# A change to a kernel

A Trainium2 kernel in raw Bass. Each change is traced through the code before it is run; then its result is given, and at the end why.

## The inputs

From the reference program:

~~~python
kernel_name = 'mk_prb_d1_jaxref_r4_eb16c9'
_drawn_inputs = setup_inputs
def setup_inputs(seed: int=0):
    np.random.seed(seed)
    _w = jnp.asarray
    def _L0_attn_setup():
        import jax, jax.numpy as jnp
        import numpy as np
        D_MODEL = 256
        STATE_DIM = 64
        BATCH = 4
        SEQ_LEN = 1024
        key = jax.random.key(seed)
        k_u, k_B, k_C = jax.random.split(key, 3)
        u = jax.random.normal(k_u, (BATCH, SEQ_LEN, D_MODEL), dtype=jnp.float32)
        log_lambda = jnp.linspace(2.94, 4.6, STATE_DIM, dtype=jnp.float32)
        B_w = jax.random.normal(k_B, (STATE_DIM, D_MODEL), dtype=jnp.float32) / np.sqrt(D_MODEL)
        C_w = jax.random.normal(k_C, (D_MODEL, STATE_DIM), dtype=jnp.float32) / np.sqrt(STATE_DIM)
        D = jnp.ones((D_MODEL,), dtype=jnp.float32)
        return {'u': u, 'log_lambda': log_lambda, 'B_w': B_w, 'C_w': C_w, 'D': D}
    _L0_attn_in = _L0_attn_setup()
    def _L0_ffn_setup():
        import jax, jax.numpy as jnp
        import numpy as np
        B, S, D, E, F = (4, 512, 256, 8, 1024)
        MIN_CAPACITY = 4
        def _make_waff():
            g = D // E
            scale = E / D
            w = np.zeros((E, D), np.float32)
            for i in range(E):
                w[i, i * g:(i + 1) * g] = scale
            return jnp.asarray(w)
        key = jax.random.key(seed)
        ks = jax.random.split(key, 6)
        inputs = jax.random.normal(ks[0], (B, S, D), dtype=jnp.float32)
        W1 = jax.random.normal(ks[1], (E, D, F), dtype=jnp.float32) * (1.0 / np.sqrt(D))
        b1 = jnp.zeros((E, F), dtype=jnp.float32)
        W2 = jax.random.normal(ks[2], (E, F, D), dtype=jnp.float32) * (1.0 / np.sqrt(F))
        b2 = jnp.zeros((E, D), dtype=jnp.float32)
        return {'inputs': inputs, 'waff': _make_waff(), 'W1': W1, 'b1': b1, 'W2': W2, 'b2': b2, 'affinity_threshold': jnp.float32(0.5)}
    _L0_ffn_in = _L0_ffn_setup()
    _d = {'L0_attn_u': _L0_attn_in['u'], 'L0_attn_log_lambda': _L0_attn_in['log_lambda'], 'L0_attn_B_w': _L0_attn_in['B_w'], 'L0_attn_C_w': _L0_attn_in['C_w'], 'L0_attn_D': _L0_attn_in['D'], 'L0_ffn_waff': _L0_ffn_in['waff'], 'L0_ffn_W1': _L0_ffn_in['W1'], 'L0_ffn_b1': _L0_ffn_in['b1'], 'L0_ffn_W2': _L0_ffn_in['W2'], 'L0_ffn_b2': _L0_ffn_in['b2'], 'L0_ffn_affinity_threshold': _L0_ffn_in['affinity_threshold']}
    _x0 = _d['L0_attn_u']
    _d['L0_attn_u'] = jax.random.normal(jax.random.fold_in(jax.random.key(seed), 1), (16, 512, 256), dtype=_x0.dtype)
    del _x0
    return _d
def setup_inputs(seed=0):
    import zlib
    import numpy as np
    out = dict(_drawn_inputs(seed))
    spreads = {'L0_attn_D': (1.0, 0.2), 'L0_ffn_b1': (0.0, 0.302), 'L0_ffn_b2': (0.0, 0.1)}
    factors = {}
    for name, (base, spread) in spreads.items():
        noise = np.random.default_rng([zlib.crc32(name.encode()), seed]).standard_normal(out[name].shape)
        drawn = base * np.exp(spread * noise) if base else spread * noise
        out[name] = jnp.asarray(drawn.astype(out[name].dtype))
    for name, factor in factors.items():
        out[name] = (out[name] * factor).astype(out[name].dtype)
    return out
~~~

## The kernel

This version passes the check below. Parts that the changes do not touch are left out, as marked.

~~~python
import concourse.bass as bass
from concourse import mybir
from contextlib import ExitStack
F32 = mybir.dt.float32
F16 = mybir.dt.float16
I32 = mybir.dt.int32
ACT = mybir.ActivationFunctionType
ALU = mybir.AluOpType
AX = mybir.AxisListType
P = 128
def moe_ssm_kernel(nc, u, log_lambda, B_w, C_w, D_w, waff, W1, b1, W2, b2, threshold, out, xn_dram, base_dram, num_dram):
    B, S, D = u.shape
    N = B_w.shape[0]
    E, _, F = W1.shape
    Q = S // P
    T = B * Q
    TE = T * E
    TOKENS = B * S
    K = D // P
    C = F // P
    W = 2 * P
    NT = TOKENS // W + E - 1
    NS = 2 * NT
    PAIRS = B // 2
    UW = K * F
    NE = N + E
    QD = Q * D
    assert N == 64 and B * E == P and K * F == C * D and PAIRS == E and NT % 2 == 1
    EPS = 1e-5
    XS = 2.0 ** 11
    NEAR = -(2.0 ** -25)
    UNITS = 2 * E
    LATE = 4
    EARLY = UNITS - LATE
    PEEL = 8
    u_v = u.rearrange("b (p q) d -> p b (q d)", q=Q)
    xn_v = xn_dram.rearrange("(b p q) d -> p b (q d)", p=P, q=Q)
    base_v = base_dram.rearrange("(b p q) d -> p b (q d)", p=P, q=Q)
# ... lines 39 to 45 stand in the diff
            return ctx.enter_context(nc.sbuf_tensor(name, [rows, cols], dt))
        def sem(name):
            return ctx.enter_context(nc.semaphore(name))
        def part(t, off, n):
            return t[:, off:off + n]
        area = sb("area", 4 * E * UW // 2)
        ring = sb("ring", 4 * UW)
        work = sb("work", 10 * QD)
        ident = sb("ident", P)
        ones = sb("ones", P)
        iota_f = sb("iota_f", NT + 1)
        iota16 = sb("iota16", P, F16)
        slot_val = sb("slot_val", B)
# ... lines 59 to 65 left out
        lam = sb("lam", 4)
# ... lines 67 to 70 left out
        exps = sb("exps", UNITS, I32)
# ... lines 72 to 75 left out
        wsum = sb("wsum", UNITS + 2)
        wmax = sb("wmax", UNITS)
        scale_w = sb("scale_w", UNITS)
# ... lines 79 to 90 left out
        search, cnt = small[:, 64:72], small[:, 72:80]
# ... lines 92 to 105 left out
        TG = T // 4
        PLANE = TG * NS // 2
        lo16 = part(area, (UNITS - 4) * UW, T * P // 2).bitcast(F16).rearrange("p (t l) -> p t l", l=P)
        plane_at = (UNITS - 2) * UW
        assert T * P // 2 <= 2 * UW and 3 * PLANE <= UW
        raw = [part(ring, n * UW, UW) for n in range(4)]
# ... lines 112 to 114 left out
        g_bc = part(work, 4 * QD, E * D)
        o = 4 * QD + E * D
        a_rows, eq_rows, key_hi, oh, aff, rden = [part(work, o + n * TE, TE) for n in range(6)]
        planes = [part(area, plane_at + n * PLANE, PLANE) for n in range(3)] + [part(work, o + 4 * TE, PLANE)]
        planes = [x.bitcast(F16).rearrange("p (t j) -> p t j", j=NS) for x in planes]
# ... lines 120 to 124 left out
        hi16, low16 = hi_f.bitcast(F16)[:, 0:T], lo_f.bitcast(F16)[:, 0:T]
# ... lines 126 to 130 left out
        scan_e, pos4, gap, pick = [part(work, n * TE, TE) for n in range(4)]
        pos_i, hi_i, lo_i = [part(work, 2 * TE + n * T, T).bitcast(I32) for n in range(3)]
        tcmp = part(work, 3 * TE, NT * E)
        key_i = part(work, 3 * TE, TE).bitcast(I32)
        stats = aff[:, 0:T * 6]
# ... lines 136 to 147 stand in the diff
        o = 3 * UW
        st_b = ring[0:N, o:o + D]
        st_c = ring[:, o + D:o + D + K * N].rearrange("p (k n) -> p k n", k=K)
        st_w = ring[0:E, o + 2 * D:o + 3 * D]
        st_b2 = ring[0:E, o + 3 * D:o + 4 * D]
        watsq = ring[:, o + 4 * D:o + 4 * D + K * E]
        iota_i = ring[:, o + 5 * D:o + 5 * D + P].bitcast(I32)
        st_b1 = ring[0:E * C, o + 6 * D:o + 6 * D + P]
# ... lines 156 to 170 left out
        ps_bu1 = psum("ps_bu1", S)
        ps_y = psum("ps_y", QD)
        ps_num = psum("ps_num", TE)
        ps_g = psum("ps_g", TE)
        ps_bu = [ps_bu0, ps_bu1]
        ps_h = [ps_t[:, 0:512], ps_t[:, 512:1024], ps_y[:, 0:512], ps_y[:, 512:1024]]
        CQ = C // 4
        QW = CQ * W
        ps_x = [ps_num, ps_g]
        ps_o = ps_bu
        s = {n: sem(n) for n in (
            "p_early", "p_late", "consts", "pe_const", "dve_const", "act_const", "lam_exp",
            "x_in0", "x_in1", "x_in2", "x_in3", "x_in4", "x_in5", "x_in6", "x_in7", "x_in8",
            "w_in0", "w_in1", "w_in2", "w_in3", "w_late",
# ... lines 185 to 194 stand in the diff
        def zero_out(i):
            return [ps_g[:, 0:2 * D], ps_t[:, S:S + 2 * D], ps_y[:, 0:2 * D], ps_y[:, 2 * D:4 * D]][i]
# ... lines 197 to 200 left out
        def wait(eng, sm, v):
            if not (isinstance(v, int) and v <= 0):
                eng.wait_ge(sm, v)
        def every_q(x, q):
# ... lines 205 to 210 stand in the diff
            eng.wait_ge(s["xt_ok"], K * (2 * i + 2))
        def home_free(eng, n):
            if n >= EARLY:
# ... lines 214 to 219 left out
        def _(sp):
            def u_in(i):
                sp.dma_start(xu_cols(i).rearrange("p (b c) -> p b c", b=2), u_v[:, 2 * i:2 * i + 2, :]).then_inc(s[f"x_in{i + 1}"], 16)
            def raw_in(n):
                e, w = unit(n)
                if n == 14:
                    sp.wait_ge(s["wsum_ok"], EARLY)
                    sp.wait_ge(s["wscale_ok"], EARLY)
                elif n == 15:
                    sp.wait_ge(base_out[7], 16)
                elif n >= 4:
                    sp.wait_ge(s["wlo_ok"], n - 3)
                    wait(sp, s["g_pe"], n - 4 - E + 1)
                if w == 0:
                    sp.dma_start(raw_at(n).rearrange("p (k f) -> p k f", k=K), w1_v[e]).then_inc(w_in[n % 4], 16)
                else:
                    sp.dma_start(raw_at(n).rearrange("p (c d) -> p c d", c=C), w2_v[e]).then_inc(w_in[n % 4], 16)
            def xn_store(i):
                sp.wait_ge(s["xn_ok"], 2 * i + 2)
                sp.dma_start(xn_v[:, 2 * i:2 * i + 2, :], xn_cols(i).rearrange("p (b c) -> p b c", b=2)).then_inc(xn_out[i], 16)
# ... lines 240 to 255 stand in the diff
            u_in(2)
            raw_in(0)
            u_in(3)
            raw_in(1)
            u_in(4)
            raw_in(2)
# ... lines 262 to 264 left out
            xn_store(0)
            sp.wait_ge(s["pe_const"], 2)
            sp.wait_ge(s["consts"], 2)
# ... lines 268 to 316 stand in the diff
                    sp.wait_ge(s["wlo_ok"], n)
                sp.dma_start(raw_late.rearrange("p (c d) -> p c d", c=C), w2_v[unit(n)[0]]).then_inc(s["w_late"], 16)
        @block.gpsimd
        def _(pool):
            g = nc.gpsimd
            link_n = [0]
            def link(ins):
                link_n[0] += 1
                ins.then_inc(s["r_pool"], 1)
                pool.wait_ge(s["r_pool"], link_n[0])
# ... lines 327 to 330 left out
            g.memset(ones[:], 1.0).then_inc(s["consts"], 1)
# ... lines 332 to 342 left out
            def gate(before):
                wait(pool, s["gates"], before)
                g.tensor_tensor(cnt[:, 5:6], ones[:, 0:1], ones[:, 0:1], ALU.add).then_inc(s["gates"], 1)
            pool.wait_ge(s["p_late"], 4 * 16)
            for b in range(B):
                pool.wait_ge(s["xn_ok"], b + 1)
                wait(pool, s["dx_ok"], 2 * b)
                g.tensor_tensor(dxn.rearrange("p (q d) -> p q d", q=Q), xn_(b).rearrange("p (q d) -> p q d", q=Q),
                                d_bc[:].rearrange("p (a d) -> p a d", a=1).to_broadcast([P, Q, D]),
# ... lines 352 to 362 stand in the diff
                g.tensor_tensor(c_bc[:, :], c_bc[:, :], g_bc[:, e * D:(e + 1) * D], ALU.add).then_inc(s["c_ok"], 1)
# ... lines 364 to 370 left out
            pool.wait_ge(s["idx_ok"], 1)
            bound = pool.to_reg(TOKENS - 1)
            def is_tile(j):
                return not isinstance(j, int) or 0 <= j < NT
            def step(m, r, gate_no):
                t_out, t_base = m - 5, m - 3
                if is_tile(m):
                    wait(pool, s["f_xt"], m - 1)
# ... lines 379 to 383 left out
                    for h in range(2):
                        g.indirect_dma_start(out=xg[r % 2][:, h * D:(h + 1) * D], out_offset=None, in_=xn_dram,
                                             in_offset=bass.IndirectOffsetOnAxis(
                                                 ap=idx_x[:, 2 * r + h:2 * r + h + 1], axis=0),
                                             bounds_check=bound, oob_is_err=False).then_inc(gx[r % 2], 16)
# ... lines 389 to 403 left out
                if is_tile(t_base):
# ... lines 405 to 407 left out
                    for h in range(2):
                        g.indirect_dma_start(out=bg[rb % 2][:, h * D:(h + 1) * D], out_offset=None, in_=base_dram,
                                             in_offset=bass.IndirectOffsetOnAxis(
                                                 ap=idx_b[:, 2 * rb + h:2 * rb + h + 1], axis=0),
                                             bounds_check=bound, oob_is_err=False).then_inc(gb[rb % 2], 16)
# ... lines 413 to 434 left out
        def _(act):
            a = nc.scalar
            act.dma_start(st_b, B_w).then_inc(s["p_early"], 16)
            act.dma_start(st_w, waff).then_inc(s["p_early"], 16)
            act.dma_start(st_c, C_w.rearrange("(k p) n -> p k n", p=P)).then_inc(s["p_early"], 16)
            act.dma_start(lam[0:N, 0:1], log_lambda).then_inc(s["p_early"], 16)
            act.dma_start(d_bc[:, :], D_w.partition_broadcast(P)).then_inc(s["p_late"], 16)
# ... lines 442 to 449 stand in the diff
                a.activation(rstd[:, cols], ve[:, cols], ACT.Sqrt).then_inc(s["std"], 1)
            def normal(b):
                act.wait_ge(s["rstd_ok"], b // 2 + 1)
                for q in range(Q):
                    t = b * Q + q
                    last = a.activation(xn_(b)[:, q * D:(q + 1) * D], xu_(b)[:, q * D:(q + 1) * D], ACT.Identity,
                                        scale=rstd[:, t:t + 1], bias=nmr[:, t:t + 1])
                last.then_inc(s["xn_ok"], 1)
            def turned(b):
                for k in range(K):
                    act.wait_ge(s["xt_ok"], K * b + k + 1)
                    wait(act, s["bu_ok"], b - 1)
                    a.copy(xnt[b % 2][:, k, :], ps_t[:, k * S:(k + 1) * S]).then_inc(s["xt_out"], 1)
            def weight_sum(n):
                act.wait_ge(w_in[n % 4], 16 * (n // 4 + 1))
                wait(act, s["wsum_ok"], n)
# ... lines 466 to 472 stand in the diff
                if i == 0:
                    act.wait_ge(s["g_pe"], E)
                    act.wait_ge(s["wsum_ok"], EARLY + 1)
                a.copy(g_bc[:, 2 * i * D:(2 * i + 2) * D], zero_out(i)).then_inc(s["g_out"], 1)
            deviation(0)
# ... lines 478 to 485 stand in the diff
                if b + 1 < B:
# ... lines 487 to 489 left out
                if b == 1:
                    act.wait_ge(s["b1_ok"], 1)
                    a.activation(small[:, 0:E], ps_g[:, 0:E], ACT.Sqrt).then_inc(s["act_const"], 1)
                    a.activation(gelu_b[:, :], b1t[:, :], ACT.Gelu).then_inc(s["gelu_ok"], 1)
# ... lines 494 to 510 stand in the diff
                chain[0] += 1
                ins.then_inc(s["search"], 1)
                act.wait_ge(s["search"], chain[0])
            def find(keys, digits, found, between):
                for n in range(digits):
                    then(a.activation(signs, keys, ACT.Sign, bias=bias, accum_out=total))
                    then(a.activation(above, total, ACT.Sign, bias=shift))
# ... lines 518 to 535 stand in the diff
                    act.wait_ge(s["f_h"], (j - 1) * 4)
                a.activation(xhi[p].rearrange("p k t -> p (k t)"), ps_x[p][:, 0:K * W], ACT.Copy,
                             scale=XS).then_inc(s["f_xhi"], 1)
            def hidden(j):
                e = act.value_load(tile_expert[0:1, bass.ds(j, 1)], min_val=0, max_val=E - 1)
                for qt in range(4):
# ... lines 542 to 544 left out
                    for c in range(qt * CQ, (qt + 1) * CQ):
# ... lines 546 to 561 stand in the diff
                for p in range(2):
                    step(i * 2 + p, p)
            hidden(NT - 1)
# ... lines 565 to 579 stand in the diff
                    wait(pe, s["xt_out"], K * (b - 1) + k + 1)
                    for q in range(Q):
# ... lines 582 to 587 stand in the diff
                for k in range(K):
                    last = t.matmul(ps_bu[b % 2][0:NE, :], bwk[:, k, :], xnt[b % 2][:, k, :], start=(k == 0), stop=(k == K - 1))
                last.then_inc(s["bu_ok"], 1)
            def routed(b):
                pe.wait_ge(s["scan_ok"], b + 1)
                for q in range(Q):
                    last = t.transpose(ps_num[:, q * P + b * E:q * P + (b + 1) * E], every_q(hs[b % 2][N:NE, :], q),
                                       ident[N:NE, N:NE])
                last.then_inc(s["num_ok"], 1)
            def states_out(b):
                pe.wait_ge(s["scan_ok"], b + 1)
                wait(pe, s["base_ok"], b)
                for q in range(Q):
# ... lines 601 to 622 stand in the diff
            pe.wait_ge(s["xt_out"], K * B)
            for q in range(Q):
                last = t.transpose(every_q(ps_t[:, 0:S], q), aff[:, q * P:(q + 1) * P], ident[:])
            last.then_inc(s["rows_t"], 1)
            pe.wait_ge(s["affsum_ok"], 1)
            t.matmul(ps_t[:, S:S + 1], ones[:], small[:, 16:17], start=True, stop=True).then_inc(s["aff_t"], 1)
# ... lines 629 to 632 left out
            t.matmul(ps_bu1[:, 0:E], ones16[:], rc16[:], start=True, stop=True).then_inc(s["counts_ok"], 1)
            states_out(B - 1)
            def zero_row(e):
                n = E + e
# ... lines 637 to 644 stand in the diff
                    pe.wait_ge(s["base_ok"], B)
                for c in range(C):
                    last = t.matmul(zero_out(e // 2)[:, e % 2 * D:(e % 2 + 1) * D],
                                    gelu_b[:, e * C + c:e * C + c + 1].to_broadcast([P, P]),
# ... lines 649 to 656 stand in the diff
                last.then_inc(s["plane_used"], 1)
# ... lines 658 to 667 left out
            def kept_rows():
                pe.wait_ge(s["kept_ok"], 1)
# ... lines 670 to 676 stand in the diff
                last.then_inc(s["kept_inv"], 1)
# ... lines 678 to 687 left out
            def up(j, p):
# ... lines 689 to 691 left out
                for qt in range(4):
                    if not (isinstance(j, int) and j < 1):
                        pe.wait_ge(s["f_gelu"], (j - 1) * 4 + (1 + qt))
                    for c in range(qt * CQ, (qt + 1) * CQ):
                        dst = ps_h[qt][:, c % CQ * W:(c % CQ + 1) * W]
# ... lines 697 to 703 left out
            def down(j, p):
# ... lines 705 to 708 left out
                if isinstance(j, int) and E - LATE <= j < E:
                    pe.wait_ge(s["wlo_ok"], E + j + 1)
# ... lines 711 to 714 left out
                for h in range(2):
                    for c in range(C):
# ... lines 717 to 720 left out
                        dst = ps_o[p][:, h * D:(h + 1) * D]
# ... lines 722 to 727 left out
            pe.wait_ge(s["idx_ok"], 1)
            pe.wait_ge(s["wlo_ok"], EARLY)
            pe.wait_ge(s["g_out"], 1)
            def step(j, p, k):
                rows_t(j + 1, 1 - p, k + p)
                if isinstance(j, int) and j == 0:
                    pe.wait_ge(s["rows_ok"], 1)
# ... lines 735 to 740 stand in the diff
                if not (isinstance(j, int) and j == 0):
# ... lines 742 to 752 left out
        def _(dve):
            v = nc.vector
            link_n = [0]
            def link(ins):
                link_n[0] += 1
                ins.then_inc(s["dve_chain"], 1)
                dve.wait_ge(s["dve_chain"], link_n[0])
# ... lines 760 to 764 left out
            def moments(b):
                dve.wait_ge(s[f"x_in{b}" if b < 2 else f"x_in{b // 2 + 1}"], 16)
                for q in range(Q):
                    c = (b * Q + q) * 6
                    last = v.bn_stats(stats[:, c:c + 6], xu_(b)[:, q * D:(q + 1) * D])
                return last
            def variance(i):
                c0, c1 = 2 * i * Q, (2 * i + 2) * Q
                for c in range(c0, c1):
                    last = v.bn_aggr(mv[:, 2 * c:2 * c + 2], stats[:, c * 6:(c + 1) * 6])
                link(last)
                v.tensor_scalar(ve[:, c0:c1], mv[:, 2 * c0:2 * c1].rearrange("p (t m) -> p t m", m=2)[:, :, 1],
                                EPS, None, ALU.add).then_inc(s["ve_ok"], 1)
            def rstd_of(i):
                c0, c1 = 2 * i * Q, (2 * i + 2) * Q
                r_, v_, n_ = rstd[:, c0:c1], ve[:, c0:c1], newt[:, c0:c1]
                dve.wait_ge(s["ve_ok"], i + 1)
                dve.wait_ge(s["std"], i + 1)
                link(v.reciprocal(r_, r_))
                link(v.scalar_tensor_tensor(out=n_, in0=r_, scalar=-0.5, in1=r_, op0=ALU.mult, op1=ALU.mult))
                link(v.tensor_tensor(n_, n_, v_, ALU.mult))
                link(v.scalar_tensor_tensor(out=r_, in0=n_, scalar=1.5, in1=r_, op0=ALU.add, op1=ALU.mult))
                v.scalar_tensor_tensor(out=nmr[:, c0:c1], in0=mv[:, 2 * c0:2 * c1].rearrange("p (t m) -> p t m", m=2)[:, :, 0],
                                       scalar=-1.0, in1=r_, op0=ALU.mult, op1=ALU.mult).then_inc(s["rstd_ok"], 1)
            def states(b):
                dve.wait_ge(s["bu_ok"], b + 1)
                wait(dve, s["y_ok"], b - 1)
                v.tensor_tensor_scan(hs[b % 2][0:NE, :], lam_c[0:NE, :].to_broadcast([NE, S]), ps_bu[b % 2][0:NE, :], 0.0,
                                     ALU.mult, ALU.add).then_inc(s["scan_ok"], 1)
            def add_y(b):
# ... lines 795 to 809 stand in the diff
                home_free(dve, n)
                v.scalar_tensor_tensor(out=low(e, w, 0, UW), in0=src, scalar=scale_w[:, n:n + 1], in1=high(e, w, 0, UW),
                                       op0=ALU.mult, op1=ALU.subtract).then_inc(s["wlo_ok"], 1)
            late_order = (14, 12, 13, 15)
            def largest(n):
                dve.wait_ge(w_in[n % 4], 16 * (n // 4 + 1))
                dve.wait_ge(s["wsum_ok"], EARLY + list(late_order).index(n))
                v.tensor_reduce(wsum[:, n:n + 1], raw_at(n), AX.X, ALU.max, apply_absolute_value=True).then_inc(s["wsum_ok"], 1)
# ... lines 818 to 821 left out
            def bt_(x):
                return x.rearrange("p (t a) -> p t a", a=1).to_broadcast([P, T, E])
            def be_(x):
                return x.rearrange("p (a e) -> p a e", a=1).to_broadcast([P, T, E])
# ... lines 826 to 844 stand in the diff
                v.tensor_copy(b1t[:, :], ps_g[:, 384:384 + E * C]).then_inc(s["b1_ok"], 1)
                dve.wait_ge(s["b1_ok"], 1)
                v.tensor_reduce(bmax[:, 0:E], b1t[:, :].rearrange("p (e c) -> p e c", c=C), AX.X, ALU.max,
                                apply_absolute_value=True).then_inc(s["bmax_ok"], 1)
            def w_norms():
                dve.wait_ge(s["act_const"], 1)
                link(v.tensor_scalar(small[:, 8:16], small[:, 0:8], 1e-30, None, ALU.max))
                link(v.reciprocal(small[:, 24:32], small[:, 8:16]))
                v.tensor_tensor(small[:, 32:40], small[:, 24:32], ps_g[:, 0:E], ALU.mult).then_inc(s["dve_const"], 1)
                dve.wait_ge(s["dve_const"], 2)
# ... lines 855 to 869 left out
            def denominators():
# ... lines 871 to 878 stand in the diff
                if b % 2 == 0 and b // 2 + 1 < PAIRS:
                    rstd_of(b // 2 + 1)
                if b + 4 < B:
                    last = moments(b + 4)
# ... lines 883 to 901 stand in the diff
                    norms()
# ... lines 903 to 911 left out
            link(v.tensor_reduce(best, te(pick), AX.X, ALU.max))
            link(v.tensor_tensor(et(oh), be_(small[:, 40:48]), bt_(best), ALU.is_equal))
            link(v.tensor_tensor_scan(scan_e, ones[:, 0:1].to_broadcast([P, TE]), oh, 0.0, ALU.mult, ALU.add))
# ... lines 915 to 921 stand in the diff
            dve.wait_ge(s["exp_ok"], 1)
# ... lines 923 to 939 left out
            v.tensor_copy(key_hi, key_i).then_inc(s["key_hi_ok"], 1)
            dve.wait_ge(s["key_hi_ok"], 1)
            link(v.tensor_scalar(key_i, eq_rows.bitcast(I32), 0xFFFF, None, ALU.bitwise_and))
            link(v.tensor_copy(eq_rows, key_i))
            low_half = eq_rows
# ... lines 945 to 968 left out
            def same(n):
                return iota16[:, 0:n].rearrange("p (a j) -> p a j", a=1).to_broadcast([P, TG, n])
            def places(g):
                def of(x, n):
                    return x[:, g * TG:(g + 1) * TG].rearrange("p (t a) -> p t a", a=1).to_broadcast([P, TG, n])
                if g == 0:
                    xn_free(dve, 7)
# ... lines 976 to 993 stand in the diff
            te_f = mask_slot[:, 0:NT]
            link(v.tensor_reduce(te_f, tc, AX.X, ALU.add))
# ... lines 996 to 1001 left out
            dve.wait_ge(s["plane_used"], 4)
# ... lines 1003 to 1010 left out
            v.tensor_copy(idx_all, iv).then_inc(s["idx_ok"], 1)
# ... lines 1012 to 1014 left out
            def kept():
                dve.wait_ge(s["lo_found"], 1)
# ... lines 1017 to 1031 left out
                v.tensor_tensor(eq_rows, eq_rows, gt, ALU.add).then_inc(s["kept_ok"], 1)
            def kept_places():
# ... lines 1034 to 1038 left out
                dve.wait_ge(s["plane_used"], 4)
# ... lines 1040 to 1044 left out
            def kept_mask():
                dve.wait_ge(s["kept_inv"], 1)
                dve.wait_ge(s["idx_ok"], 1)
                v.tensor_scalar(mask_slot, ps_bu1[:, 0:NS], 0.5, None, ALU.is_ge).then_inc(s["mask_ok"], 1)
            def tile_scales():
# ... lines 1050 to 1052 left out
                v.tensor_scalar(inv_in[:, :].bitcast(I32), tmp_i[:, 0:E], 23, None, ALU.logical_shift_left).then_inc(s["scales_ok"], 1)
                dve.wait_ge(s["scales_ok"], 1)
                link(v.scalar_tensor_tensor(out=small[:, 48:56], in0=inv_in[:, :], scalar=float(D) * 2.0 ** 15 * XS,
# ... lines 1056 to 1062 stand in the diff
                link(v.tensor_scalar(tmp_i[:, 0:E], tmp_i[:, 0:E], 381.0, None, ALU.add))
                link(v.tensor_scalar(tmp_i[:, 0:E], tmp_i[:, 0:E], 1.0, 254.0, ALU.max, ALU.min))
                link(v.tensor_scalar(inv_out[:, :].bitcast(I32), tmp_i[:, 0:E], 23, None, ALU.logical_shift_left))
# ... lines 1066 to 1105 left out
            def step(j, p, k):
# ... lines 1107 to 1109 left out
                if first:
                    kept()
# ... lines 1112 to 1119 stand in the diff
                    dve.wait_ge(s["c_ok"], E)
                if isinstance(j, int) and 2 <= j < 2 + LATE:
                    low_part(EARLY + j - 2, raw_late)
# ... lines 1123 to 1159 left out
~~~

## The check

Each version is built for the chip and then run in the instruction-level simulator with its race detector on. The run must end, and the outputs must be finite and agree with the reference within bounds. A version can fail by a data race, a semaphore race, a deadlock, NaN or inf, wrong values, a read of memory that it has not written, or a refusal by the build. The simulator fills memory that was never written with NaN and refuses most reads of bytes that still belong to an earlier tile.

## Change 1, to the kernel above

~~~diff
--- before.py
+++ after.py
@@ -39,7 +39,6 @@
     out_rows = out.rearrange("b s d -> (b s) d")
     w1_v = W1.rearrange("e (k p) f -> e p k f", p=P)
     w2_v = W2.rearrange("e (c p) d -> e p c d", p=P)
-    bound_rows = num_dram.rearrange("r (n c) -> (r n) c", c=P)
     bmax_rows = num_dram.rearrange("(r m) c -> r (m c)", m=2)[8:9, :]
     with ExitStack() as ctx:
         def sb(name, cols, dt=F32, rows=P):
@@ -136,12 +135,6 @@
         mv, ve, nmr, newt = a_rows[:, 0:2 * T], a_rows[:, 2 * T:3 * T], a_rows[:, 3 * T:4 * T], a_rows[:, 4 * T:5 * T]
         junk = g_bc[:, 0:UW // 2].bitcast(F16)
         b1_all = g_bc[:, UW // 2:UW // 2 + E * P]
-        def wall(n):
-            if n < 6:
-                return part(eq_rows, n % 2 * P, P)
-            if n < EARLY:
-                return part(g_bc, UW // 2 + n % 2 * P, P)
-            return part(ring, 4 * UW - (n % 2 + 1) * P, P)
         raw_late = part(work, 4 * QD + E * D, UW)
         def raw_at(n):
             return {14: g_bc, 15: part(area, (UNITS - 1) * UW, UW)}.get(n, raw[n % 4])
@@ -185,10 +178,10 @@
             "ve_ok", "std", "rstd_ok", "xn_ok", "xt_ok", "xt_out", "bu_ok", "scan_ok", "num_ok", "y_ok", "dx_ok", "base_ok",
             "xn_out0", "xn_out1", "xn_out2", "xn_out3", "xn_out4", "xn_out5", "xn_out6", "xn_out7",
             "base_out0", "base_out1", "base_out2", "base_out3", "base_out4", "base_out5", "base_out6", "base_out7",
-            "wsum_ok", "bound_out", "bound_in", "wscale_ok", "whi_ok", "wlo_ok", "g_pe", "g_out", "c_ok", "b1_ok",
+            "wsum_ok", "bound_ok", "wscale_ok", "whi_ok", "wlo_ok", "g_pe", "g_out", "c_ok", "b1_ok",
             "dve_chain", "r_pool", "bmax_ok", "bmax_out", "bmax_in", "bmax_used", "scales_ok",
             "xnorm_ok", "xroot_ok", "gelu_ok", "aff_ok", "affsum_ok", "rows_t", "aff_t", "rows_ok", "oh_ok", "counts_ok", "exp_ok",
-            "search", "key_hi_ok", "hi_found", "key_lo_ok", "lo_found", "halves_ok", "rows_of_ok", "planes_ok", "plane_used", "idx_ok",
+            "search", "key_hi_ok", "hi_found", "key_lo_ok", "lo_found", "places_ok", "plane_used", "idx_ok",
             "kept_ok", "kept_t", "kept_read", "slots_ok", "kept_inv", "mask_ok",
             "gx0", "gx1", "gb0", "gb1", "sc0", "sc1", "ix", "ib", "gates", "cleared",
             "f_xt", "f_xhi", "f_xlo", "f_h", "f_gelu", "f_hhi", "f_hlo", "f_y", "f_yr", "f_ym", "f_o")}
@@ -205,6 +198,8 @@
             return x.rearrange("n (p q) -> n q p", q=Q)[:, q, :]
         def unit(n):
             return n % E, n // E
+        SUMS = (1, 2, 3, 4, 6, 7, 8, 9, 10, 11, 12, 14)
+        HIGHS = (3, 4, 5, 6, 7, 8, 9, 11, 12, 13, 14, 15)
         def xn_free(eng, i):
             eng.wait_ge(xn_out[i], 16)
             eng.wait_ge(s["dx_ok"], 2 * (2 * i + 2))
@@ -240,16 +235,6 @@
             def base_store(i):
                 sp.wait_ge(s["base_ok"], 2 * i + 2)
                 sp.dma_start(base_v[:, 2 * i:2 * i + 2, :], xu_cols(i).rearrange("p (b c) -> p b c", b=2)).then_inc(base_out[i], 16)
-            def bound(n):
-                sp.wait_ge(s["wsum_ok"], n + 1 if n < EARLY else UNITS)
-                sp.dma_start(bound_rows[n:n + 1, :].rearrange("a (p w) -> (a p) w", w=1), wsum[:, n:n + 1]).then_inc(s["bound_out"], 16)
-                sp.wait_ge(s["bound_out"], 16 * n + 16)
-                wait(sp, s["wscale_ok"], n - 1)
-                if n == 6:
-                    sp.wait_ge(s["bmax_used"], 1)
-                if n >= EARLY:
-                    sp.wait_ge(s["wlo_ok"], EARLY)
-                sp.dma_start(wall(n), bound_rows[n:n + 1, :].rearrange("a c -> (a c)").partition_broadcast(P)).then_inc(s["bound_in"], 16)
             for b in range(2):
                 sp.dma_start(xu_(b), u_v[:, b, :]).then_inc(s[f"x_in{b}"], 16)
             u_in(1)
@@ -268,49 +253,35 @@
             raw_in(3)
             sp.wait_ge(s["bmax_ok"], 1)
             sp.dma_start(bmax_rows.rearrange("a (p e) -> (a p) e", e=E), bmax[:, 0:E]).then_inc(s["bmax_out"], 16)
-            bound(0)
+            xn_store(1)
+            base_store(0)
             sp.wait_ge(s["bmax_out"], 16)
             sp.dma_start(b1_all, bmax_rows.rearrange("a c -> (a c)").partition_broadcast(P)).then_inc(s["bmax_in"], 16)
-            xn_store(1)
-            bound(1)
-            base_store(0)
-            bound(2)
             xn_store(2)
             raw_in(4)
-            bound(3)
+            base_store(1)
             raw_in(5)
-            base_store(1)
             xn_store(3)
             raw_in(6)
-            bound(4)
+            base_store(2)
             raw_in(7)
-            base_store(2)
-            bound(5)
             xn_store(4)
-            bound(6)
             raw_in(8)
             base_store(3)
-            bound(7)
+            raw_in(9)
             xn_store(5)
-            raw_in(9)
             raw_in(10)
             base_store(4)
-            bound(8)
+            xn_store(6)
             raw_in(11)
-            xn_store(6)
-            bound(9)
             base_store(5)
-            bound(10)
             xn_store(7)
-            bound(11)
             base_store(6)
             raw_in(12)
             raw_in(13)
             raw_in(14)
             base_store(7)
             raw_in(15)
-            for n in range(EARLY, UNITS):
-                bound(n)
             sp.wait_ge(s["mask_ok"], 1)
             for n in range(EARLY, UNITS):
                 if n > EARLY:
@@ -352,11 +323,6 @@
                                 ALU.mult).then_inc(s["dx_ok"], 1)
                 pool.wait_ge(s["dx_ok"], 2 * b + 1)
                 g.tensor_tensor(xu_(b), xu_(b), dxn, ALU.add).then_inc(s["dx_ok"], 1)
-            for i in range(4):
-                pool.wait_ge(s["halves_ok"], i + 1)
-                g.tensor_tensor(planes[i], planes[i],
-                                slot_val[:, :].rearrange("p (t a) -> p t a", a=1).to_broadcast([P, TG, NS]),
-                                ALU.mult).then_inc(s["planes_ok"], 1)
             def add_zero_row(e):
                 pool.wait_ge(s["g_out"], e // 2 + 1)
                 wait(pool, s["c_ok"], e)
@@ -442,8 +408,6 @@
             act.dma_start(st_b2, b2).then_inc(s["p_late"], 16)
             act.dma_start(st_b1, b1.rearrange("e (c p) -> (e c) p", p=P)).then_inc(s["p_late"], 16)
             act.dma_start(thr_bc[:, :], threshold.partition_broadcast(P)).then_inc(s["p_late"], 16)
-            act.wait_ge(s["p_early"], 4 * 16)
-            a.activation(lam[0:N, 1:2], lam[0:N, 0:1], ACT.Exp, scale=-1.0).then_inc(s["lam_exp"], 1)
             def deviation(i):
                 cols = slice(2 * i * Q, (2 * i + 2) * Q)
                 act.wait_ge(s["ve_ok"], i + 1)
@@ -466,7 +430,7 @@
                 a.activation(junk, raw_at(n), ACT.Abs, accum_out=wsum[:, n:n + 1]).then_inc(s["wsum_ok"], 1)
             def high_part(n, src):
                 e, w = unit(n)
-                act.wait_ge(s["wscale_ok"], n + 1)
+                act.wait_ge(s["wscale_ok"], min(n, EARLY) + 1)
                 home_free(act, n)
                 a.activation(high(e, w, 0, UW), src, ACT.Copy, scale=scale_w[:, n:n + 1]).then_inc(s["whi_ok"], 1)
             def zero_rows(i):
@@ -478,8 +442,8 @@
             normal(0)
             normal(1)
             turned(0)
-            sums = {1: [0], 2: [1], 3: [2], 4: [3], 6: [4], 7: [5], 8: [6], 9: [7], 11: [8], 12: [9], 13: [10], 14: [11]}
-            highs = {3: [0], 4: [1], 5: [2], 6: [3], 8: [4], 9: [5], 10: [6], 11: [7], 13: [8], 14: [9], 15: [10]}
+            act.wait_ge(s["p_early"], 4 * 16)
+            a.activation(lam[0:N, 1:2], lam[0:N, 0:1], ACT.Exp, scale=-1.0).then_inc(s["lam_exp"], 1)
             for b in range(B):
                 if b % 2 == 0 and b // 2 + 1 < PAIRS:
                     deviation(b // 2 + 1)
@@ -494,17 +458,16 @@
                 if b == 13:
                     act.wait_ge(s["xnorm_ok"], 1)
                     a.activation(sq0, xnorm, ACT.Sqrt).then_inc(s["xroot_ok"], 1)
-                for n in highs.get(b, []):
-                    high_part(n, raw_at(n))
-                for n in sums.get(b, []):
-                    weight_sum(n)
+                if b in HIGHS:
+                    high_part(HIGHS.index(b), raw_at(HIGHS.index(b)))
+                if b in SUMS:
+                    weight_sum(SUMS.index(b))
             act.wait_ge(s["aff_ok"], 1)
             a.activation(signs, aff, ACT.Copy, accum_out=small[:, 16:17]).then_inc(s["affsum_ok"], 1)
             act.wait_ge(s["rows_t"], 1)
             a.copy(a_rows, ps_t[:, 0:S]).then_inc(s["rows_ok"], 1)
             act.wait_ge(s["aff_t"], 1)
             a.activation(small[:, 20:21], ps_t[:, S:S + 1], ACT.Exp, scale=-1.0 / (TOKENS * E), bias=thr_bc[:, :]).then_inc(s["exp_ok"], 1)
-            high_part(11, raw[3])
             bias, total, above, shift = [search[:, n:n + 1] for n in range(4)]
             chain = [0]
             def then(ins):
@@ -518,18 +481,15 @@
                     last = a.activation(bias, above, ACT.Identity, scale=-(2.0 ** (digits - 2 - n)), bias=bias)
                     if n < digits - 1:
                         then(last)
-                        between(n)
+                        if between:
+                            between(n)
                 last.then_inc(found, 1)
-            def first_half(n):
-                pass
             def second_half(n):
-                if n == 7:
+                if n == 8:
                     for i in range(E // 2):
                         zero_rows(i)
-            act.wait_ge(s["key_hi_ok"], 1)
-            find(key_hi, 14, s["hi_found"], first_half)
-            act.wait_ge(s["key_lo_ok"], 1)
-            find(key_hi, 16, s["lo_found"], second_half)
+                if n == 10:
+                    split_x(0, 0)
             def split_x(j, p):
                 act.wait_ge(s["f_xt"], j + 1)
                 if not (isinstance(j, int) and j < 2):
@@ -546,16 +506,18 @@
                         ins = a.activation(h32[:, c * W:(c + 1) * W], ps_h[qt][:, c % CQ * W:(c % CQ + 1) * W], ACT.Gelu,
                                            bias=b1t[:, bass.ds(e * C + c, 1)], scale=inv_in[:, bass.ds(e, 1)])
                     ins.then_inc(s["f_gelu"], 1)
-            act.wait_ge(s["idx_ok"], 1)
-            act.wait_ge(s["scales_ok"], 1)
             def step(j, p):
                 split_x(j + 1, 1 - p)
                 hidden(j)
                 if isinstance(j, int) and 2 <= j < 2 + LATE:
                     act.wait_ge(s["w_late"], 16 * (j - 1))
                     high_part(EARLY + j - 2, raw_late)
-            split_x(0, 0)
+            act.wait_ge(s["key_hi_ok"], 1)
+            find(key_hi, 14, s["hi_found"], None)
+            act.wait_ge(s["key_lo_ok"], 1)
+            find(key_hi, 16, s["lo_found"], second_half)
             act.wait_ge(s["wsum_ok"], UNITS)
+            act.wait_ge(s["scales_ok"], 1)
             for j in range(PEEL):
                 step(j, j % 2)
             with act.Fori(PEEL // 2, NT // 2) as i:
@@ -565,15 +527,7 @@
         @block.tensor
         def _(pe):
             t = nc.tensor
-            pe.wait_ge(s["p_early"], 4 * 16)
             pe.wait_ge(s["consts"], 1)
-            for k in range(K):
-                t.transpose(ps_bu1[:, k * N:(k + 1) * N], st_b[:, k * P:(k + 1) * P], ident[0:N, 0:N])
-            for k in range(K):
-                t.transpose(ps_bu1[0:N, 128 + k * P:128 + (k + 1) * P], st_c[:, k, :], ident[:])
-            for k in range(K):
-                last = t.transpose(ps_bu1[:, 384 + k * E:384 + (k + 1) * E], st_w[:, k * P:(k + 1) * P], ident[0:E, 0:E])
-            last.then_inc(s["pe_const"], 1)
             def turn(b):
                 pe.wait_ge(s["xn_ok"], b + 1)
                 for k in range(K):
@@ -582,6 +536,15 @@
                         last = t.transpose(every_q(ps_t[:, k * S:(k + 1) * S], q),
                                            xn_(b)[:, q * D + k * P:q * D + (k + 1) * P], ident[:])
                     last.then_inc(s["xt_ok"], 1)
+            turn(0)
+            pe.wait_ge(s["p_early"], 4 * 16)
+            for k in range(K):
+                t.transpose(ps_bu1[:, k * N:(k + 1) * N], st_b[:, k * P:(k + 1) * P], ident[0:N, 0:N])
+            for k in range(K):
+                t.transpose(ps_bu1[0:N, 128 + k * P:128 + (k + 1) * P], st_c[:, k, :], ident[:])
+            for k in range(K):
+                last = t.transpose(ps_bu1[:, 384 + k * E:384 + (k + 1) * E], st_w[:, k * P:(k + 1) * P], ident[0:E, 0:E])
+            last.then_inc(s["pe_const"], 1)
             def states_in(b):
                 pe.wait_ge(s["xt_out"], K * (b + 1))
                 wait(pe, s["scan_ok"], b - 1)
@@ -601,22 +564,32 @@
                     last = t.matmul(ps_y[:, q * D:(q + 1) * D], every_q(hs[b % 2][0:N, :], q), ct[0:N, :],
                                     start=True, stop=True)
                 last.then_inc(s["y_ok"], 1)
-            turn(0)
-            pe.wait_ge(s["p_late"], 4 * 16)
+            def constants():
+                pe.wait_ge(s["p_late"], 4 * 16)
+                t.matmul(ps_g[:, 128:128 + D], ones[0:E, :], st_b2, start=True, stop=True)
+                t.transpose(ps_g[:, 384:384 + E * C], st_b1, ident[0:E * C, 0:E * C])
+                for k in range(K):
+                    last = t.matmul(ps_g[:, 0:E], ones[:], watsq[:, k * E:(k + 1) * E], start=(k == 0), stop=(k == K - 1))
+                last.then_inc(s["pe_const"], 1)
+            def bound(n, dst):
+                return t.matmul(dst, wsum[:, n:n + 1].to_broadcast([P, P]), ident[:], start=True, stop=True)
             pe.wait_ge(s["dve_const"], 1)
-            t.matmul(ps_g[:, 128:128 + D], ones[0:E, :], st_b2, start=True, stop=True)
-            t.transpose(ps_g[:, 384:384 + E * C], st_b1, ident[0:E * C, 0:E * C])
-            for k in range(K):
-                last = t.matmul(ps_g[:, 0:E], ones[:], watsq[:, k * E:(k + 1) * E], start=(k == 0), stop=(k == K - 1))
-            last.then_inc(s["pe_const"], 1)
             for b in range(B):
                 if b + 1 < B:
                     turn(b + 1)
                 states_in(b)
+                if b == 0:
+                    constants()
                 if b > 0:
                     routed(b - 1)
                     if b < B - 1:
                         states_out(b - 1)
+                if b - 1 in SUMS:
+                    n = SUMS.index(b - 1)
+                    pe.wait_ge(s["wsum_ok"], n + 1)
+                    pe.wait_ge(s["dve_const"], 2)
+                    wait(pe, s["wscale_ok"], n)
+                    bound(n, ps_g[:, 0:P]).then_inc(s["bound_ok"], 1)
             routed(B - 1)
             states_out(B - 2)
             pe.wait_ge(s["aff_ok"], 1)
@@ -637,8 +610,7 @@
                 pe.wait_ge(w_in[n % 4], 16 * (n // 4 + 1))
                 if e == 0:
                     pe.wait_ge(s["gelu_ok"], 1)
-                    pe.wait_ge(s["act_const"], 1)
-                    pe.wait_ge(s["dve_const"], 2)
+                    pe.wait_ge(s["wscale_ok"], EARLY)
                 if e == 2:
                     pe.wait_ge(s["exp_ok"], 1)
                 if e == 4:
@@ -649,8 +621,7 @@
                                     raw_at(n)[:, c * D:(c + 1) * D], start=(c == 0), stop=(c == C - 1))
                 last.then_inc(s["g_pe"], 1)
             def tokens_of(g):
-                pe.wait_ge(s["rows_of_ok"], g + 1)
-                pe.wait_ge(s["planes_ok"], g + 1)
+                pe.wait_ge(s["places_ok"], g + 1)
                 for i in range(TG):
                     last = t.matmul(ps_num[:, g * NS:(g + 1) * NS], lo16[:, g * TG + i, :], planes[g][:, i, :],
                                     start=(i == 0), stop=(i == TG - 1))
@@ -670,7 +641,13 @@
                 for q in range(Q):
                     last = t.transpose(ps_bu0[:, q * P:(q + 1) * P], every_q(eq_rows, q), ident[:])
                 last.then_inc(s["kept_t"], 1)
+            def late_bounds():
+                pe.wait_ge(s["wsum_ok"], UNITS)
+                for n in range(EARLY, UNITS):
+                    last = bound(n, ps_bu1[:, (n - EARLY) * P:(n - EARLY + 1) * P])
+                last.then_inc(s["bound_ok"], 1)
             def kept_slots():
+                pe.wait_ge(s["wscale_ok"], EARLY + 1)
                 pe.wait_ge(s["slots_ok"], 1)
                 for i in range(T):
                     last = t.matmul(ps_bu1[:, 0:NS], lo16[:, i, :], planes[i // TG][:, i % TG, :], start=(i == 0), stop=(i == T - 1))
@@ -735,6 +712,7 @@
                     pe.wait_ge(s["g_out"], PAIRS // 2)
                 up(j, p)
                 if isinstance(j, int) and j == 0:
+                    late_bounds()
                     kept_rows()
                 if isinstance(j, int) and j == 1:
                     kept_slots()
@@ -795,15 +773,20 @@
                 dve.wait_ge(s["y_ok"], b + 1)
                 dve.wait_ge(s["dx_ok"], 2 * b + 2)
                 v.tensor_tensor(xu_(b), ps_y[:, :], xu_(b), ALU.add).then_inc(s["base_ok"], 1)
-            def weight_scales(n):
-                dve.wait_ge(s["bound_in"], 16 * n + 16)
-                m, ex = wmax[:, n:n + 1], exps[:, n:n + 1]
-                link(v.tensor_reduce(m, wall(n), AX.X, ALU.max))
+            def scale_from(n, count, sums):
+                m, ex = wmax[:, n:n + count], exps[:, n:n + count]
+                link(v.tensor_reduce(m, sums.rearrange("p (n c) -> p n c", c=P), AX.X, ALU.max))
                 link(v.tensor_scalar(ex, m.bitcast(I32), 23, None, ALU.logical_shift_right))
                 link(v.tensor_scalar(ex, ex, -1.0, 268.0, ALU.mult, ALU.add))
                 link(v.tensor_scalar(ex, ex, 250.0, 4.0, ALU.min, ALU.max))
-                v.tensor_scalar(scale_w[:, n:n + 1].bitcast(I32), ex, 23, None,
+                v.tensor_scalar(scale_w[:, n:n + count].bitcast(I32), ex, 23, None,
                                 ALU.logical_shift_left).then_inc(s["wscale_ok"], 1)
+            def weight_scales(n):
+                dve.wait_ge(s["bound_ok"], n + 1)
+                scale_from(n, 1, ps_g[:, 0:P])
+            def late_scales():
+                dve.wait_ge(s["bound_ok"], EARLY + 1)
+                scale_from(EARLY, LATE, ps_bu1[:, 0:LATE * P])
             def low_part(n, src):
                 e, w = unit(n)
                 dve.wait_ge(s["whi_ok"], n + 1)
@@ -826,19 +809,19 @@
             moments(0)
             link(moments(1))
             variance(0)
+            rstd_of(0)
+            moments(2)
+            link(moments(3))
+            variance(1)
             dve.wait_ge(s["pe_const"], 1)
             v.tensor_copy(bwk[:, :, 0:N], ps_bu1[:, 0:K * N].rearrange("p (k n) -> p k n", k=K))
             v.tensor_copy(ct[0:N, :], ps_bu1[0:N, 128:128 + D])
             link(v.tensor_copy(bwk[:, :, N:NE], ps_bu1[:, 384:384 + K * E].rearrange("p (k n) -> p k n", k=K)))
             v.tensor_tensor(watsq.rearrange("p (k n) -> p k n", k=K), bwk[:, :, N:NE], bwk[:, :, N:NE], ALU.mult).then_inc(s["dve_const"], 1)
-            rstd_of(0)
             dve.wait_ge(s["lam_exp"], 1)
             dve.wait_ge(s["consts"], 1)
             link(v.tensor_scalar(lam[0:N, 2:3], lam[0:N, 1:2], 1.0, None, ALU.add))
             link(v.reciprocal(lam[0:N, 3:4], lam[0:N, 2:3]))
-            moments(2)
-            link(moments(3))
-            variance(1)
             def setup():
                 dve.wait_ge(s["pe_const"], 2)
                 v.tensor_copy(c_bc[:, :], ps_g[:, 128:128 + D])
@@ -871,8 +854,6 @@
                 link(v.tensor_tensor(te(den), bt_(xnorm), be_(wnorm[:, :]), ALU.mult))
                 link(v.tensor_scalar(den, den, 1e-9, None, ALU.add))
                 link(v.reciprocal(rden, den))
-            lows = {4: [0], 5: [1], 6: [2], 7: [3], 9: [4], 10: [5], 11: [6], 12: [7], 14: [8], 15: [9]}
-            scales = {3: [0], 4: [1], 5: [2], 6: [3], 8: [4], 9: [5], 10: [6], 11: [7], 13: [8], 14: [9], 15: [10]}
             for b in range(B):
                 if b > 1:
                     add_y(b - 2)
@@ -883,19 +864,19 @@
                     if b % 2 == 1:
                         link(last)
                         variance((b + 3) // 2)
-                for n in scales.get(b, []):
-                    weight_scales(n)
                 if b == 13:
                     link(v.memset(cnt[:, 0:1], 0.0))
                     square_norms()
                 states(b)
-                for n in lows.get(b, []):
-                    low_part(n, raw_at(n))
+                if b - 1 in SUMS:
+                    weight_scales(SUMS.index(b - 1))
+                if b - 1 in HIGHS and HIGHS.index(b - 1) < 10:
+                    low_part(HIGHS.index(b - 1), raw_at(HIGHS.index(b - 1)))
                 if b == 0:
                     setup()
-                if b == 3:
+                if b == 1:
                     w_norms()
-                if b == 4:
+                if b == 8:
                     dve.wait_ge(s["bmax_in"], 16)
                     v.tensor_reduce(bmax[:, E:2 * E], b1_all.rearrange("a (p e) -> a e p", e=E), AX.X, ALU.max).then_inc(s["bmax_used"], 1)
                 if b == 14:
@@ -915,7 +896,6 @@
             so_far = scan_e.rearrange("p (e t) -> p e t", e=E)[:, :, T - 1]
             v.tensor_copy(rc16[:], so_far).then_inc(s["oh_ok"], 1)
             add_y(B - 2)
-            weight_scales(11)
             dve.wait_ge(s["rows_ok"], 1)
             cap = small[:, 21:22]
             link(v.tensor_scalar(eq_rows, a_rows, 0.0, 0.0, ALU.is_ge, ALU.add, accum_out=cnt[:, 2:3]))
@@ -976,18 +956,23 @@
                 if g == 3:
                     dve.wait_ge(s["rows_t"], 1)
                     dve.wait_ge(s["affsum_ok"], 1)
-                v.tensor_tensor(planes[g], same(NS), of(hi16, NS), ALU.is_equal).then_inc(s["halves_ok"], 1)
+                link(v.tensor_tensor(planes[g], same(NS), of(hi16, NS), ALU.is_equal))
                 if g == 0:
                     xn_free(dve, 6)
                     dve.wait_ge(base_out[6], 16)
-                v.tensor_tensor(lo16[:, g * TG:(g + 1) * TG, :], same(P), of(low16, P), ALU.is_equal).then_inc(s["rows_of_ok"], 1)
+                v.tensor_tensor(lo16[:, g * TG:(g + 1) * TG, :], same(P), of(low16, P), ALU.is_equal)
+                v.tensor_tensor(planes[g], planes[g], slot_val[:, :].rearrange("p (t a) -> p t a", a=1).to_broadcast([P, TG, NS]),
+                                ALU.mult).then_inc(s["places_ok"], 1)
+            def second_digits():
+                dve.wait_ge(s["hi_found"], 1)
+                v.tensor_scalar(search[:, 4:5], search[:, 0:1], -1.0, None, ALU.mult)
+                link(v.tensor_scalar(key_hi, key_hi, search[:, 0:1], 2.0 ** 17, ALU.add, ALU.mult))
+                v.memset(search[:, 0:1], -(2.0 ** 15 - 0.5))
+                v.tensor_tensor(key_hi, key_hi, low_half, ALU.add).then_inc(s["key_lo_ok"], 1)
             for g in range(4):
                 places(g)
-            dve.wait_ge(s["hi_found"], 1)
-            v.tensor_scalar(search[:, 4:5], search[:, 0:1], -1.0, None, ALU.mult)
-            link(v.tensor_scalar(key_hi, key_hi, search[:, 0:1], 2.0 ** 17, ALU.add, ALU.mult))
-            v.memset(search[:, 0:1], -(2.0 ** 15 - 0.5))
-            v.tensor_tensor(key_hi, key_hi, low_half, ALU.add).then_inc(s["key_lo_ok"], 1)
+                if g == 2:
+                    second_digits()
             tc = tcmp.rearrange("p (j e) -> p j e", e=E)
             link(v.tensor_tensor(tc, iota_f[:, 0:NT].rearrange("p (j a) -> p j a", a=1).to_broadcast([P, NT, E]),
                                  t_incl.rearrange("p (a e) -> p a e", a=1).to_broadcast([P, NT, E]), ALU.is_ge))
@@ -1056,7 +1041,7 @@
                                             in1=bmax[:, E:2 * E], op0=ALU.mult, op1=ALU.add))
                 power_of_two(h_scale[:, :], small[:, 48:56], E, exp_h[:, :])
             def out_scales():
-                dve.wait_ge(s["wscale_ok"], UNITS)
+                dve.wait_ge(s["wscale_ok"], EARLY + 1)
                 ex_out = exps[:, E:2 * E]
                 link(v.scalar_tensor_tensor(out=tmp_i[:, 0:E], in0=ex_out, scalar=-1.0, in1=exp_h[:, :],
                                             op0=ALU.mult, op1=ALU.subtract))
@@ -1112,8 +1097,7 @@
                 h_parts(j, p)
                 if first:
                     kept_places()
-                    for n in range(EARLY, UNITS):
-                        weight_scales(n)
+                    late_scales()
                 if second:
                     kept_mask()
                     out_scales()
~~~

### Trace

1. Hunks in diff order.
- `bound_rows`, `wall` and SP's `bound(n)` go. These were the DRAM broadcasts of the `wsum` columns.
- The semaphore list drops `bound_out`, `bound_in`, `halves_ok`, `rows_of_ok` and `planes_ok`, and gains `bound_ok` and `places_ok`.
- `SUMS` and `HIGHS` replace the dicts on ACT and DVE, and the SP order is thinned and reordered.
- Pool loses the multiply of `planes` by `slot_val`.
- ACT: the `lam` Exp moves behind `turned(0)`, `high_part(11)` moves into the loop, and `split_x(0, 0)` moves inside the second `find`.
- PE: `turn(0)` comes first, `constants()` runs at b = 0, `bound` writes `ps_g[:, 0:P]`, `late_bounds` writes `ps_bu1`, and the waits of `zero_row`, `tokens_of` and `kept_slots` change.
- DVE: `rstd_of(0)` and `variance(1)` move up, `scale_from` reads PSUM, `w_norms` moves to b = 1 and the bmax read to b = 8. `places` multiplies by itself, `second_digits` follows group 2, and `late_scales` makes one increment for four units.

2. Sizes: Q=4, T=64, TE=512, K=2, C=8, UW=2048, NT=39, NS=78, UNITS=16, EARLY=12, LATE=4, TG=16. `SUMS` and `HIGHS` hold 12 entries each, so every early unit is named once.

3. Is the start acyclic? PE's `turn(0)` waits `xn_ok` 1. ACT's `normal(0)` waits `rstd_ok` 1. DVE now runs `rstd_of(0)` before `dve.wait_ge(s["pe_const"], 1)`, and it needs only `std` 1 from `deviation(0)`, the first ACT work. `turned(0)` then gets `xt_ok` 1 and 2. PE goes on to `pe_const`, ACT to `lam_exp`, and DVE takes both. With the old DVE order this would have locked; the move of `rstd_of(0)` closes it.

4. `ps_bu1` holds the constants, and b = 1 writes it in `states_in(1)`. PE waits `dve_const` 1 before its loop, which follows the copies out of `ps_bu1`. `constants()` at b = 0 reads `watsq`, also covered by `dve_const` 1, and `p_late` covers the staged biases. `raw_in(3)` overwrites that ring quarter only after `pe_const` 2.

5. Does `bound` compute the right thing? `wsum[:, n:n+1].to_broadcast([P, P])` is lhsT and `ident` is rhs, so out[m, c] = sum over k of wsum[k]·ident[k, c] = wsum[c] in every row. The max over c is what `wall` gave. A broadcast stationary operand already stands in `gelu_b[...].to_broadcast([P, P])`. The reduce has one PSUM input and an SBUF output. Shapes are [P,1,128] to [P,1] early, and [P,4,128] to [P,4] late.

6. Bank `ps_g`, first trip: `bound(0)` runs at PE b = 2 and waits `wsum_ok` 1 (ACT b = 1), `dve_const` 2 and `wscale_ok` 0. `dve_const` 2 comes from the operation of `w_norms` at DVE b = 1 that reads `ps_g[:, 0:E]`. It follows the copies of `c_bc` and `b1t` on the same FIFO engine, and follows ACT's Sqrt through `act_const`. Next trips: `bound(n)` waits `wscale_ok` n, which follows the read of n−1. Last: `bound(11)` at b = 15. `zero_row(0)` writes `ps_g` after `wscale_ok` 12, so its dropped `act_const` and `dve_const` waits are implied. The Trainium skill's PSUM page makes same-bank access by two engines an error; these waits order every pair.

7. Does ACT, PE or DVE wait on itself? `high_part(n)` at ACT b = HIGHS[n] needs DVE's `weight_scales(n)` at b = SUMS[n]+1. The pairs (ACT, DVE) are (3,2), (4,3), (5,4), (6,5), (7,7), (8,8), (9,9), (11,10), (12,11), (13,12), (14,13), (15,15).

The equal ones are the suspects. At b = 8, DVE needs `std` 6 only if `rstd_of(5)` is met, and `deviation(5)` is at the head of ACT b = 8. `states(8)` needs `bu_ok` 9 from `turned(8)`. The printed `turned` waits and PE's `turn(b + 1)` fit a `turned(b + 1)` in iteration b ahead of `high_part`; those exact lines are left out, but they are unchanged. `bound(5)` needs `wsum_ok` 6 from ACT b = 7. At b = 15, `bound(11)` needs ACT b = 14 only. No cycle shows.

8. SP's queue is in order, so each wait there can hold later loads.
- `base_store(0)` needs `base_ok` 2, from `add_y(1)` at DVE b = 3.
- The `bmax_in` copy now follows it, and DVE reads it at b = 8, which is later. At the old place, b = 4, this would also have held.
- `raw_in(4)` needs `wlo_ok` 1 (DVE b = 4) and is used by ACT b = 6.
- `raw_in(5)` needs `base_ok` 4 and `wlo_ok` 2 (DVE b = 5), for ACT b = 7.
- `raw_in(8)` needs `wlo_ok` 5 (DVE b = 8), for ACT b = 10.
- `raw_in(10)` needs `wlo_ok` 7 (DVE b = 10), for ACT b = 12.
- `raw_in(11)` needs `base_ok` 10 (DVE b = 11) and `wlo_ok` 8 (DVE b = 12), for ACT b = 14.

DVE b depends on ACT at most b−1 for low parts and on ACT b for the deviation, so all are reachable.

9. The body of `home_free` for early units is left out. If homes share `area` with the x pairs, as `xn_free(dve, 6)` with `base_out[6]` for `lo16` suggests, odd n would need `base_out[n // 2]`. Then n = 3 at ACT b = 6 needs `base_ok` 4 (DVE b = 5), n = 5 at ACT b = 8 needs `base_ok` 6 (DVE b = 7), and n = 11 at ACT b = 15 needs `base_ok` 12 (DVE b = 13). SP has reached those stores under step 8.

10. `low_part` in the loop covers 0 to 9, at DVE b = HIGHS[n]+1, the last at b = 14. Units 10 and 11 were outside the old dict too, so their calls stand in lines left out. `high_part(11)` now runs earlier, which only relaxes them.

11. Pool used to multiply `planes`; now DVE writes `planes[g]`, links, writes `lo16`, and multiplies in place with `places_ok`. The link orders the read after the write. `lo16` completes before the next FIFO operation's increment. Who writes `slot_val`? That line is left out; a setup write on Pool would precede Pool's `dx_ok`, on which DVE's `add_y` has waited by then. PE's `tokens_of` waits `places_ok` g+1, four increments for four groups.

12. `second_digits` after group 2 waits `hi_found`. ACT's first `find` needs only `key_hi_ok`, already given. `places(3)` waits `rows_t` and `affsum_ok`, both older. The moved body touches `search` and `key_hi`, which places does not write by any printed line.

13. `split_x(0, 0)` at n = 10 waits `f_xt` 1. PE reaches its first row transposes after `idx_ok`, `wlo_ok` 12 and `g_out` 1. `zero_rows` at n = 8 gives all four `g_out`, which also frees Pool's `add_zero_row`. `idx_ok` comes from DVE code before `kept()`, the one that waits `lo_found`. So `find` does not wait on itself, provided the low parts of 10 and 11 stand before `kept()`. The dropped `idx_ok` wait on ACT follows through `f_xt`. The chain is safe, since `between(n)` follows `then(last)`. The aliasing of `xhi` and `signs` is left out. Iterations n = 8 and 10 exist, as digits is 16.

14. Late path: PE at j = 0 runs `late_bounds` after `up(0)`, waiting `wsum_ok` 16. It writes columns 0 to 511 of `ps_bu1`, one bank; each matmul is a closed group, so clearing bits harms no data. The earlier read of `ps_bu1` for the counts precedes `idx_ok`. DVE's `late_scales` waits `bound_ok` 13 (12 + 1). `kept_slots` waits `wscale_ok` 13 before overwriting `ps_bu1`. `kept_rows` uses `ps_bu0`. `high_part(n >= 12)` waits min(n,12)+1 = 13, and `out_scales` waits 13. SP's `raw_in(14)` still waits 12. No printed wait asks for 16.

15. Does DVE's step 0 lock with PE? `kept()` needs `lo_found`, `h_parts(0)` needs `hidden(0)`, and PE's `kept_rows` needs `kept_ok`, given before `late_scales`. PE issues `late_bounds` ahead of that. The order is consistent.

16. Weighing: no printed line shows a fault. The riskiest new access is the PE write of `ps_g[:, 0:P]` beside the DVE read, closed by `wait(pe, s["wscale_ok"], n)` with `dve_const` 2. The residual risk is `split_x(0, 0)` inside `find`, through unseen aliases or the unseen place of the last low parts. The forecast is a pass.

Verdict before the run: it passes the check (chance of passing: 75 in 100).

### Result

The version passed the check. It also gave the right result on a Trainium2 chip.

## Why change 1 passed

A near version deadlocked:

~~~text
DeadlockException: Deadlock detected!
simulate(): machine quiescent with 9 timeline(s) still parked — deadlock:
  The program has branches, so an instruction said to be still to come may never run.
  Core 0: DVE is stuck at I-8377 (TensorScalarPtr, kernel.py:1046): wscale_ok (Sem151) is 13 and must be >= 16. Everything found on this core that adds to it has run; DVE I-8341 (TensorScalarPtr, kernel.py:782) is the last in program order.
  Core 0: SP is stuck at I-133 (DMACopy, kernel.py:289): wlo_ok (Sem153) is 12 and must be >= 13. DVE I-8450 (TensorScalarPtr, kernel.py:794) would add 1, but comes 30 instructions after I-8377, where DVE is stuck; 3 more instructions would add to it.
[cut]
~~~

From that version to this one:

~~~diff
--- before.py
+++ after.py
@@ -1042,5 +1042,5 @@
                 power_of_two(h_scale[:, :], small[:, 48:56], E, exp_h[:, :])
             def out_scales():
-                dve.wait_ge(s["wscale_ok"], UNITS)
+                dve.wait_ge(s["wscale_ok"], EARLY + 1)
                 ex_out = exps[:, E:2 * E]
                 link(v.scalar_tensor_tensor(out=tmp_i[:, 0:E], in0=ex_out, scalar=-1.0, in1=exp_h[:, :],
~~~

The deciding rule comes from the code: a wait must not ask for more than all increments of its semaphore add up to. `late_scales` replaces four calls, each with its own increment, by one `scale_from(EARLY, LATE, ...)` ending in a single `.then_inc(s["wscale_ok"], 1)`. The total falls from 16 to 12 + 1 = 13. `dve.wait_ge(s["wscale_ok"], EARLY + 1)` in `out_scales` therefore asks for exactly what exists. ACT's `min(n, EARLY) + 1` and PE's `EARLY + 1` in `kept_slots` follow the same count.

The near version differs only in that `out_scales` line, which still says `UNITS`. Its message fits: DVE is stuck with `wscale_ok` at 13 needing 16, and everything that adds to it has run. I-8341, the last adder in program order, is likely the end of `late_scales`. SP is then parked in the late-unit loop at `sp.wait_ge(s["wlo_ok"], n)` with n = 13, holding 12. The next adder, I-8450, likely the first late `low_part`, stands behind the blocked DVE instruction. `UNITS` was harmless in the passing kernel because `for n in range(EARLY, UNITS)` made four separate increments.

The trace in hindsight. The forecast was right. Step 14 decided it: 12 early increments plus one late, with `kept_slots`, `high_part` and `out_scales` all at 13 and "No printed wait asks for 16". The recount agrees, and the near version's message shows 13 as the final value. Step 16 ranked `ps_g` as the riskiest access; the near version broke instead on the count that step 14 had closed. Steps 9 and 10 (`home_free`, low parts of units 10 and 11), part of 11 (who writes `slot_val`) and part of 13 (aliases, place of the last low parts) rested on left-out lines. The pass and the correct chip result show that none of these doubts led to a failure in this version.

To carry over. When several per-item semaphore increments are merged into one, total the increments again and compare every remaining wait on that semaphore, on all engines, with the new total.
